# A change to a kernel

A Trainium2 kernel in raw Bass. Each change is traced through the code before it is run; then its result is given, and at the end why.

## The inputs

From the reference program:

~~~python
kernel_name = 'mk_flamingo_gated_d1_seqx_r4_3b7e6b'
~~~

The reference program's inputs, by name, type and shape:

~~~text
x: float32 [32, 112, 256]
ctx_1024: float32 [32, 375, 256]
g_xattn: float32 [1]
g_ffn: float32 [1]
L0_xattn_Wq: float32 [256, 256]
L0_xattn_bq: float32 [256]
L0_xattn_Wk: float32 [256, 256]
L0_xattn_bk: float32 [256]
L0_xattn_Wv: float32 [256, 256]
L0_xattn_bv: float32 [256]
L0_xattn_Wo: float32 [256, 256]
L0_xattn_bo: float32 [256]
L0_ffn_w_router: float32 [8, 256]
L0_ffn_w1: float32 [8, 256, 352]
L0_ffn_w2: float32 [8, 352, 256]
L0_ffn_w3: float32 [8, 256, 352]
~~~

## The kernel

This version passes the check below. Parts that the changes do not touch are left out, as marked.

~~~python
import concourse.bass as bass
from concourse import mybir
from concourse.alu_op_type import AluOpType as ALU
from contextlib import ExitStack
def flamingo(nc, x, ctx_kv, g_xattn, g_ffn, Wq, bq, Wk, bk, Wv, bv, Wo, bo, w_router, w1, w2, w3, out):
    f32, f32r, i32, bf16 = mybir.dt.float32, mybir.dt.float32r, mybir.dt.int32, mybir.dt.bfloat16
    ACT, AX = mybir.ActivationFunctionType, mybir.AxisListType
    B, SQ, EMB = x.shape
    SK = ctx_kv.shape[2]
    HEADS, HD = 16, EMB // 16
    KC = 3
    KW = SK // KC
    P = 128
    DC = EMB // P
    PAIRS = HEADS // 2
    SKP = SK + 1
    QW = 2 * SQ
    KQ = SKP + QW
    LN_EPS = 1e-5
    ONE_ROW = 96
    NSLOT = 3
    NX = 16
    GB = 4
    NG = B // GB
    NE, _, F = w1.shape
    TOK = B * SQ
    TOP = 2
    FC = (F + P - 1) // P
    TILES = TOP * TOK // P + NE - 1
    PER_E = TOK // P
    ROWS = (NE * PER_E + NE) * P
    EARLY, SNAP = 28, 4
    TW = 64
    NS = 3
    NXG, NY = 6, 4
    NI, NIS, GATE = 16, 8, 19
    xn_dram = nc.dram_tensor("xn_scratch", (TOK + P, EMB), f32, kind="Internal").ap()
    table = nc.dram_tensor("slot_table", (ROWS, 2), i32, kind="Internal").ap()
    ctx = ExitStack()
    late = ExitStack()
    with ctx, late:
        def sb(name, shape, dt=f32):
            return ctx.enter_context(nc.sbuf_tensor(name, shape, dt))
        def sem(name):
            return ctx.enter_context(nc.semaphore(name))
# ... lines 46 to 62 left out
        KLO, QHI, KHI, QLO = 0, SKP, KQ, KQ + SKP
        v_sb = sb("v_sb", [KW, NSLOT, KC, HEADS, HD + 1])
        negmax = sb("negmax", [SQ, 2, 2, 4])
        negmax_t = sb("negmax_t", [8, 2, SQ], f32r)
        NP = 14
# ... lines 68 to 71 left out
        lg = sb("lg", [SQ, 2, GB, NE])
# ... lines 73 to 76 left out
        both = sb("both", [SQ, GB, NE], bf16)
# ... lines 78 to 84 left out
        before, ones = sb("before", [SQ, SQ], bf16), sb("ones", [SQ, SQ], bf16)
# ... lines 86 to 89 left out
        n_tiles, n_rest, ct_a, ct_b, n_gap = (sb(n, [1, NE]) for n in ("n_tiles", "n_rest", "ct_a", "ct_b", "n_gap"))
# ... lines 91 to 102 left out
        split = late.enter_context(nc.sbuf_tensor("split", [P, 2, DC, 2 * KQ], f32r))
        stack = late.enter_context(nc.sbuf_tensor("stack", [ONE_ROW + 1, NSLOT, PAIRS, KQ], f32r))
        late.close()
        w3_lo, w3_hi = sb("w3_lo", [P, NE, F]), sb("w3_hi", [P, NE, F])
        w2_sb = sb("w2_sb", [P, FC, NE, EMB])
# ... lines 108 to 110 left out
        ps = ctx.enter_context(nc.psum_tensor("ps", [P, 8, 512], f32))
        WARM = 56
        MAXB, EXPB, PVB, BA, BB_, BC = 0, 2, 4, 5, 6, 7
        XTB, AB, BB, HTB, YB = 0, 1, 2, 3, 4
# ... lines 115 to 133 left out
        s_max_ps, s_max, s_nm_ps, s_nm_t = (sem(n) for n in ("s_max_ps", "s_max", "s_nm_ps", "s_nm_t"))
# ... lines 135 to 139 left out
        s_xn2, s_xn2_ps, s_xn2_t, s_lg_ps, s_lg = (sem(n) for n in ("s_xn2", "s_xn2_ps", "s_xn2_t", "s_lg_ps", "s_lg"))
        s_xn2st = [sem(f"s_xn2st{n}") for n in range(GB)]
        s_wr_ps, s_wr_t = sem("s_wr_ps"), sem("s_wr_t")
        s_shift, s_rexp, s_both, s_cum, s_rank = (sem(n) for n in ("s_shift", "s_rexp", "s_both", "s_cum", "s_rank"))
# ... lines 144 to 147 left out
        s_tot, s_map = sem("s_tot"), sem("s_map")
        s_w13, s_w2 = sem("s_w13"), sem("s_w2")
# ... lines 150 to 154 left out
        FIRST, LAST = -3, B
        MAX_IN = (0, 1, 2, 3, 5, 7, 9, 10)
        MAP_AT = [(GB * SNAP + n, k) for n, k in ((8, 2), (8, 5), (9, 1), (9, 2), (9, 5), (11, 2), (11, 5), (12, 2), (12, 5), (13, 1), (13, 2), (13, 5))]
        SPARE = 32 * DC + 16 * (B - GB * (SNAP + 1))
        LG, RK, CT = 384, 400, 440
        UNITS = [list(range(n, n + GB)) for n in range(0, B, GB)]
        NU = len(UNITS)
        def routed_in(i):
            if i == B - 1:
                return NU - 2
            return (i - 6) // GB if i >= 6 and (i - 6) % GB == 0 and (i - 6) // GB < NU - 2 else None
        def settled_in(i):
            return (i - 7) // GB if i >= 7 and (i - 7) % GB == 0 and (i - 7) // GB < NU - 2 else None
        def placed_before(u):
            return TOP * sum(len(UNITS[n]) for n in range(u % 2, u, 2))
        def placed(n, g):
            return 16 * TOP * sum(len(UNITS[u]) for u in range(g, n, 2))
        def wait(eng, s, v):
            if v > 0:
                eng.wait_ge(s, v)
        def place_of(n):
            return (n - B) % NSLOT
        def max_banks(c, t):
            if c == 0 and t % 2:
                return EXPB, EXPB + 1
            return (BB_, BC) if c == B - 1 and t in (3, 5) else (MAXB, MAXB + 1)
        def stacked(n):
            return 256 * (n // NSLOT + 1) - (96 if n % NSLOT == 0 else 0)
        def live(n):
            return n if 0 <= n < B else None
        def raw_of(b):
            return ctx_raw[:, :, :] if b >= NSLOT else staged[1][:, DC * SK * b:DC * SK * b + DC * SK].rearrange("p (c s) -> p c s", c=DC)
        def xrow(n):
            return xa[:, n % NX, :]
        def bc_e(ap):
            return ap.rearrange("p (b o) -> p b o", o=1).broadcast_to([SQ, GB, NE])
        def bc_b(ap):
            return ap.rearrange("p (o e) -> p o e", o=1).broadcast_to([SQ, GB, NE])
        block = ctx.enter_context(nc.Block())
        @block.sync
        def _(sp):
            def load_ctx(b):
                if b > NSLOT:
                    sp.wait_ge(s_clo, b)
                sp.dma_start(raw_of(b), ctx_kv[b, :, :].rearrange("(c p) s -> p c s", p=P)).then_inc(s_ctx[b % NSLOT], 16)
            def load_x(g):
                if g >= 4:
                    wait(sp, s_xn2, GB * (g - 3))
                    for n in range(GB):
                        wait(sp, s_x2st[n], 16 * (g - 3))
                sp.dma_start(xa[:, GB * g % NX:GB * g % NX + GB, :], x[GB * g:GB * g + GB, :, :].rearrange("b q d -> q b d")).then_inc(s_x[g % 4], 16)
# ... lines 206 to 208 left out
            sp.dma_start(wk_raw, Wk.rearrange("(k p) n -> p k n", p=P)).then_inc(s_wk, 16)
            sp.dma_start(bq_sb[:, :], bq.rearrange("(k p) -> p k", p=P), allow_slow_non_contiguous=True).then_inc(s_wq, 16)
            sp.dma_start(bk_sb[:, :], bk.rearrange("(k p) -> p k", p=P), allow_slow_non_contiguous=True).then_inc(s_wk, 16)
            sp.dma_start(wv_raw, Wv.rearrange("(k p) n -> p k n", p=P)).then_inc(s_wv, 16)
            load_ctx(1)
            load_ctx(2)
            def store_x2(b):
                wait(sp, s_st2, b + 1)
                sp.dma_start(out[SQ * b:SQ * b + SQ, :], xrow(b)).then_inc(s_x2st[b % GB], 16)
            def store_xn2(r):
                if r == GB * (SNAP + 1):
                    sp.wait_ge(s_spare, SPARE)
                sp.wait_ge(s_xn2 if r < B - 1 else s_xn2_end, min(r + 1, B - 1) if r < B - 1 else 1)
                sp.dma_start(xn_dram[SQ * r:SQ * r + SQ, :], xn2[:, r % GB, :]).then_inc(s_xn2st[r % GB], 16)
            def load_idx(t):
                at = sp.value_load(s_idx[0:1, t:t + 1], min_val=0, max_val=ROWS // P - 1)
                wait(sp, s_idx_in[t % NIS], 16 * (t // NIS))
                sp.dma_start(idx[:, t % NI, :], table.rearrange("(t p) c -> t p c", p=P)[bass.ds(at, 1), :, :].rearrange("t p c -> p (t c)")
                             ).then_inc(s_idx_in[t % NIS], 16)
            for i in range(FIRST, LAST + 1):
                s, a = live(i + 2), live(i + 3)
                if i == LAST - 2:
                    sp.wait_ge(s_map, 1)
                    for g in range(2):
                        sp.wait_ge(s_scat[g], placed(SNAP + 1, g))
                    sp.sem_inc(s_met_sp, 1)
                if a is not None and NSLOT - 1 <= a < B - 1:
                    load_ctx(a + 1)
                if s is not None:
# ... lines 238 to 241 left out
                    def from_high(g):
                        rows, pr = slice(32 * g, 32 * g + 32), slice(DC * g, DC * g + DC)
                        sp.dma_start(dst[0:32, pr, 0:SKP], src[rows, :, KHI:KHI + SKP]).then_inc(s_stack[s % NSLOT], 16)
                        sp.dma_start(dst[0:32, pr, SKP:KQ], src[rows, :, QHI:QHI + QW]).then_inc(s_stack[s % NSLOT], 16)
                    def from_low(g):
                        rows, pr = slice(32 * g, 32 * g + 32), slice(DC * g, DC * g + DC)
                        sp.dma_start(dst[32:64, pr, :], src[rows, :, KLO:KLO + KQ]).then_inc(s_stack[s % NSLOT], 16)
                        sp.dma_start(dst[64:96, pr, :], src[rows, :, KHI:KHI + KQ]).then_inc(s_stack[s % NSLOT], 16)
# ... lines 250 to 257 left out
                    else:
# ... lines 259 to 261 left out
                        for g in range(4):
                            from_high(g)
                            from_low(g)
                if live(i - 2) is not None:
                    store_x2(i - 2)
                if live(i - 3) is not None:
                    store_xn2(i - 3)
                if i == -1:
# ... lines 270 to 272 left out
                if i == 1:
                    sp.wait_ge(s_pad, 2)
                    sp.dma_start(table.rearrange("(p n) c -> p (n c)", n=256), pad_tab[:, :, :, :].rearrange("p a b c -> p (a b c)")).then_inc(s_tab0, 16)
                    for n in range(DC):
                        sp.dma_start(out[TOK:TOK + P, P * n:P * n + P], ident[:, :]).then_inc(s_spare, 16)
                        sp.dma_start(xn_dram[TOK:TOK + P, P * n:P * n + P], ident[:, :]).then_inc(s_spare, 16)
                for n in range(GB * (SNAP + 1) + 2 * i - 2, GB * (SNAP + 1) + 2 * i) if 1 <= i <= (B - GB * (SNAP + 1)) // 2 else ():
                    sp.dma_start(xn_dram[SQ * n:SQ * n + SQ, :], x[n, :, :]).then_inc(s_spare, 16)
                if i == 3:
                    sp.wait_ge(s_tab0, 16)
                for n in (2 * i - 6, 2 * i - 5) if 3 <= i < 8 else (i + 2,) if 8 <= i < 14 else ():
                    sp.dma_start(w1_sb[:, n // NE, n % NE, :], w1[n % NE, P * (n // NE):P * (n // NE) + P, :]).then_inc(s_w13, 16)
                if i >= 7 and i % GB == 3 and (i + 9) // GB < NG:
                    load_x((i + 9) // GB)
                if i == LAST - 2:
                    sp.wait_ge(s_stack[(B - 1) % NSLOT], stacked(B - 1))
                    sp.wait_ge(s_w13, 16 * DC * NE)
                    for e in range(NE):
                        sp.dma_start(w3_lo[:, e, :], w3[e, 0:P, :]).then_inc(s_w13, 16)
                    sp.wait_ge(s_exp_ps, 12 * (B - 2) + 6)
                    sp.wait_ge(s_nmrow[0][(B - 1) % NSLOT], 32 * ((B - 1) // NSLOT + 1))
                    for e in range(NE):
                        if e == 3:
                            sp.wait_ge(s_exp_ps, 12 * (B - 1))
                        sp.dma_start(w3_hi[:, e, :], w3[e, P:2 * P, :]).then_inc(s_w13, 16)
                    for t in range(4):
                        load_idx(t)
                if i == LAST - 1:
                    sp.wait_ge(s_nmrow[1][(B - 1) % NSLOT], 32 * ((B - 1) // NSLOT + 1))
                    for c in range(FC):
                        n = min(P, F - P * c)
                        sp.dma_start(w2_sb[0:n, c, :, :], w2[:, P * c:P * c + n, :].rearrange("e p d -> p e d")).then_inc(s_w2, 16)
                    for t in range(4, NI):
                        load_idx(t)
            store_xn2(B - 2)
            store_x2(B - 1)
            store_xn2(B - 1)
            for t in range(TILES):
                sp.wait_ge(s_add[t % NIS], 16 * (t // NIS + 1))
                sp.sem_inc(s_done, 1)
                if t + NI < EARLY:
                    load_idx(t + NI)
                if t == GATE:
                    sp.wait_ge(s_map, 2)
                    for g in range(2):
                        sp.wait_ge(s_scat[g], placed(NU, g))
                    sp.sem_inc(s_met_sp, 1)
                    for n in range(EARLY, NI + GATE - 3):
                        load_idx(n)
                elif t > GATE and t + NI - 4 < TILES:
                    load_idx(t + NI - 4)
        @block.gpsimd
        def _(gp):
            gp.memset(ident[:, :], 0.0).then_inc(s_ident, 1)
# ... lines 327 to 336 left out
            for m in (KLO, KHI):
                last = gp.memset(split[:, :, :, m + SK:m + SKP].bitcast(f32), 0.0)
            last.then_inc(s_split0, 1)
            gp.wait_ge(s_split0, 1)
# ... lines 341 to 345 left out
            gp.wait_ge(s_msk, 1)
            def nm_rows(c, half):
                wait(gp, s_nm_t, 2 * c + half + 1)
                wait(gp, s_exp_ps, 12 * (c - NSLOT + 1))
                gp.sem_inc(s_met_gp, 1)
                dst = stack[ONE_ROW:ONE_ROW + 1, place_of(c), 4 * half:4 * half + 4, :].bitcast(f32)
                for h in range(2):
                    gp.dma_start(dst[:, :, SKP + SQ * h:SKP + SQ * h + SQ],
                                 negmax_t[4 * h:4 * h + 4, half, :].bitcast(f32)).then_inc(s_nmrow[half][c % NSLOT], 16)
            def stack_first():
                src, dst = split[:, 0, :, :].bitcast(f32), stack[:, place_of(0), :, :].bitcast(f32)
# ... lines 357 to 367 left out
            def place(u, j, k):
                gp.wait_ge(s_slots, u + 1)
                gp.sem_inc(s_met_gp, 1)
                gp.indirect_dma_start(table, bass.IndirectOffsetOnAxis(ap=slots_i[:, u % 2, GB * k + j:GB * k + j + 1], axis=0),
                                      pay[:, UNITS[u][j], k, :], None).then_inc(s_scat[u % 2], 16)
            def ctx_low(a):
                gp.wait_ge(s_chi, a + 1)
                gp.wait_ge(s_clo, a)
                gp.tensor_tensor(ctx_l[:, a % NSLOT, :, 0:SK], raw_of(a),
                                 ctx_h[:, a % NSLOT, :, 0:SK].bitcast(f32), ALU.subtract).then_inc(s_clo, 1)
            def queries(a):
                gp.wait_ge(s_q_raw, a + 1)
# ... lines 380 to 450 left out
            def stored(n_batches):
                for n in range(GB):
                    gp.wait_ge(s_xn2st[n], 16 * (n_batches // GB))
                    gp.wait_ge(s_x2st[n], 16 * (n_batches // GB))
                gp.sem_inc(s_met_gp, 1)
            def gather(t):
                gp.wait_ge(s_idx_in[t % NIS], 16 * (t // NIS + 1))
                wait(gp, s_xg_ps, t - NXG + 1)
                gp.sem_inc(s_met_gp, 1)
                gp.indirect_dma_start(xg[:, t % NXG, :], None, xn_dram, bass.IndirectOffsetOnAxis(ap=idx[:, t % NI, 0:1], axis=0)
                                      ).then_inc(s_xg[t % NXG], 16)
            def add(t):
                if t > 0:
                    done = gp.value_load(w_idx[0:1, t:t + 1], min_val=1, max_val=TILES)
                    gp.wait_ge(s_done, done)
                gp.wait_ge(s_y, t + 1)
                gp.sem_inc(s_met_gp, 1)
                gp.indirect_dma_start(out, bass.IndirectOffsetOnAxis(ap=idx[:, t % NI, 0:1], axis=0), y[:, t % NY, :], None,
                                      compute_op=ALU.add).then_inc(s_add[t % NIS], 16)
            AHEAD = 4
# ... lines 471 to 485 left out
        def _(act):
            def load_x(g):
                act.dma_start(xa[:, GB * g:GB * g + GB, :], x[GB * g:GB * g + GB, :, :].rearrange("b q d -> q b d")).then_inc(s_x[g], 16)
            def load_out_weights(g):
                for m in range(2):
                    act.dma_start(wo_sb[64 * g + 32 * m:64 * g + 32 * m + 32, :, :],
                                  Wo.rearrange("(m k g r) n -> m g r k n", m=2, k=2, g=2)[m, g, :, :, :]).then_inc(s_wo, 16)
                    act.dma_start(bv_col[64 * g + 32 * m:64 * g + 32 * m + 32, :],
                                  bv.rearrange("(m k g r) -> m g r k", m=2, k=2, g=2)[m, g, :, :], allow_slow_non_contiguous=True).then_inc(s_bv, 16)
            act.dma_start(gates_in[:, 0:1], g_xattn.rearrange("(a b) -> a b", a=1).broadcast_to([SQ, 1])).then_inc(s_gate, 16)
            act.dma_start(gates_in[:, 1:2], g_ffn.rearrange("(a b) -> a b", a=1).broadcast_to([SQ, 1])).then_inc(s_gate, 16)
# ... lines 497 to 499 left out
            def root1(g):
                act.wait_ge(s_half1, g + 1)
                act.activation(lnv1[:, :], half1[:, :], ACT.Ln, scale=-2.0).then_inc(s_ln1, 1)
                act.wait_ge(s_ln1, g + 1)
                act.activation(lnr1[:, :], lnv1[:, :], ACT.Exp, scale=-0.5).then_inc(s_rs1, 1)
            def turned(t):
                act.wait_ge(s_xg_ps, t + 1)
                wait(act, s_b, t - NS + 1)
                act.activation(xg_t[:, t % NS, :, :], ps[:, XTB, 0:DC * P], ACT.Copy).then_inc(s_xg_t, 1)
            def root2(r):
                act.wait_ge(s_half2, r + 1)
                act.activation(lnv2[:, :], half2[:, :], ACT.Ln, scale=-2.0).then_inc(s_ln2, 1)
                act.wait_ge(s_ln2, r + 1)
                act.activation(lnr2[:, :], lnv2[:, :], ACT.Exp, scale=-0.5).then_inc(s_rs2, 1)
            def route_exp(u):
                act.wait_ge(s_shift, u + 1)
                act.activation(r_exp[:, :], r_exp[:, :], ACT.Exp).then_inc(s_rexp, 1)
            def value_out(s, ch, bank):
                act.wait_ge(s_v_ps, KC * s + ch + 1)
                if ch == 0:
                    wait(act, s_pv, 4 * (s - NSLOT + 1))
                act.activation(v_sb[:, s % NSLOT, ch, :, 0:HD], ps[0:KW, bank, 0:EMB].rearrange("p (h d) -> p h d", d=HD), ACT.Copy).then_inc(s_v, 1)
            def ctx_high(a):
                act.wait_ge(s_ctx[a % NSLOT], 16 * (a // NSLOT + 1))
                wait(act, s_v_ps, KC * (a - NSLOT + 1))
                act.activation(ctx_h[:, a % NSLOT, :, 0:SK], raw_of(a), ACT.Copy).then_inc(s_chi, 1)
            act.wait_ge(s_x[0], 16)
            load_out_weights(0)
# ... lines 528 to 532 left out
            def step(i):
# ... lines 534 to 536 left out
                for k in range(12):
# ... lines 538 to 543 left out
                    if k == 10 and r is not None:
                        act.wait_ge(s_xn2_ps, r + 1)
                        wait(act, s_lg_ps, r - GB + 1)
                        act.activation(xn2_t[:, r % GB, :, :], ps[:, BC, 0:DC * SQ], ACT.Copy).then_inc(s_xn2_t, 1)
                    if b is not None:
# ... lines 549 to 565 left out
                    if k == 3 and a is not None:
                        act.wait_ge(s_xn_ps, a + 1)
                        wait(act, s_q_ps, a)
                        act.activation(xn_t[:, :, :], ps[:, BB_, P:P + DC * SQ], ACT.Copy).then_inc(s_xn_t, 1)
                    if k in ((7, 9) if i == FIRST else (4, 9)) and a is not None:
                        m = k // 9
                        act.wait_ge(s_k_ps, DC * a + m + 1)
                        if a >= 2:
                            act.wait_ge(s_stack[(a - 2) % NSLOT], stacked(a - 2))
                        act.activation(split[:, a % 2, m, KHI:KHI + SK], ps[:, BB_ if m else BC, 0:SK], ACT.Identity, bias=bk_sb[:, m:m + 1]).then_inc(s_khi, 1)
                    if k == 6 and a is not None:
                        act.wait_ge(s_q_ps, a + 1)
# ... lines 578 to 600 left out
                    if k == 10 and i == B - 1:
                        turned(0)
            def negmax_out(c, half, bank):
                act.wait_ge(s_nm_ps, 2 * c + half + 1)
                if c > 0:
                    act.wait_ge(s_nmrow[half][(c - 1) % NSLOT], 32 * ((c - 1) // NSLOT + 1))
                act.activation(negmax_t[:, half, :], ps[0:8, bank, 0:SQ], ACT.Copy).then_inc(s_nm_t, 1)
            def third_batch():
                value_out(0, 2, BC)
                act.wait_ge(s_xn_ps, 3)
                act.activation(xn_t[:, :, :], ps[:, BB_, P:P + DC * SQ], ACT.Copy).then_inc(s_xn_t, 1)
                act.wait_ge(s_q_ps, 3)
                act.wait_ge(s_qhi, 2)
# ... lines 614 to 618 left out
                for m in range(DC):
                    act.wait_ge(s_k_ps, 2 * DC + m + 1)
                    act.activation(split[:, 0, m, KHI:KHI + SK], ps[:, BB_ if m else BC, 0:SK], ACT.Identity, bias=bk_sb[:, m:m + 1]).then_inc(s_khi, 1)
            for i in range(FIRST, LAST):
                step(i)
# ... lines 624 to 627 left out
            def attention_out(e):
                act.wait_ge(s_pv, 4 * e + 4)
                act.wait_ge(s_ot_ps, e)
                act.activation(pv_t[:, :, :], ps[:, PVB, 0:4 * SQ], ACT.Copy).then_inc(s_pv_t, 1)
            def out_turned(e):
                act.wait_ge(s_on_ps, e + 1)
                act.wait_ge(s_o_ps, e)
                act.activation(o_t[:, :, :], ps[:, BA, 0:DC * SQ], ACT.Copy).then_inc(s_o_t, 1)
            def norm_turned(r):
                act.wait_ge(s_xn2_ps, r + 1)
                act.wait_ge(s_lg_ps, r - GB + 1)
                act.activation(xn2_t[:, r % GB, :, :], ps[:, BC, 0:DC * SQ], ACT.Copy).then_inc(s_xn2_t, 1)
            root2(B - 2)
            route_exp(NU - 2)
            for t in range(TILES + 1):
# ... lines 643 to 648 left out
                if t > 0:
                    act.wait_ge(s_h_ps, t)
                    wait(act, s_y_ps, t - 1)
                    act.activation(h_t[:, :, :], ps[:, HTB, 0:FC * P], ACT.Copy).then_inc(s_h_t, 1)
                if t == 3:
                    norm_turned(B - 1)
                if t + 1 < TILES:
                    turned(t + 1)
                if t == 0:
                    norm_turned(B - 2)
                if t == 1:
                    out_turned(B - 1)
                if t == 2:
                    act.preload_act_table_set("natural_log_exp_and_others")
                    root2(B - 1)
                if t == 4:
                    act.preload_act_table_set("natural_log_exp_and_others")
                    route_exp(NU - 1)
        @block.vector
        def _(dve):
            chain = [0]
            def link(ins):
                chain[0] += 1
                ins.then_inc(s_link, 1)
                dve.wait_ge(s_link, chain[0])
            def ctx_low(a):
                dve.wait_ge(s_chi, a + 1)
                dve.tensor_tensor(ctx_l[:, a, :, 0:SK], raw_of(a), ctx_h[:, a, :, 0:SK].bitcast(f32),
                                  ALU.subtract).then_inc(s_clo, 1)
            def weight_low(raw, low, high, n):
                dve.wait_ge(s_whi, n)
                dve.tensor_tensor(low[:, :, :], raw, high[:, :, :].bitcast(f32), ALU.subtract).then_inc(s_wlo, 1)
            def rows_of(g, rows):
                dve.wait_ge(s_x[g % 4], 16 * (g // 4 + 1))
                for n in rows:
                    last = dve.bn_stats(st1[:, n, :], xrow(GB * g + n))
                link(last)
                for n in rows:
                    last = dve.bn_aggr(mv1[:, g % 2, n, :], st1[:, n, :])
                if GB - 1 in rows:
                    link(last)
                    halve1(g)
            def halve1(g):
                dve.tensor_scalar(half1[:, :], mv1[:, g % 2, :, 1], LN_EPS, -0.5, ALU.add, ALU.mult).then_inc(s_half1, 1)
            def polish1(g):
                dve.wait_ge(s_rs1, g + 1)
                link(dve.tensor_tensor(lnt1[:, :], lnr1[:, :], lnr1[:, :], ALU.mult))
                link(dve.tensor_tensor(lnt1[:, :], lnt1[:, :], half1[:, :], ALU.mult))
                dve.scalar_tensor_tensor(out=rstd1[:, g % 2, :], in0=lnt1[:, :], scalar=1.5, in1=lnr1[:, :], op0=ALU.add,
                                         op1=ALU.mult).then_inc(s_rstd1, 1)
                dve.wait_ge(s_rstd1, g + 1)
            def polish2(r):
                dve.wait_ge(s_rs2, r + 1)
                link(dve.tensor_tensor(lnt2[:, :], lnr2[:, :], lnr2[:, :], ALU.mult))
                link(dve.tensor_tensor(lnt2[:, :], lnt2[:, :], half2[:, :], ALU.mult))
                dve.scalar_tensor_tensor(out=rstd2[:, r % 2:r % 2 + 1], in0=lnt2[:, :], scalar=1.5, in1=lnr2[:, :], op0=ALU.add,
                                         op1=ALU.mult).then_inc(s_rstd2, 1)
            def route(u, part):
                n = len(UNITS[u])
                first, nn = UNITS[u][0], n * NE
                lgu, eq, lg2 = lg[:, u % 2, 0:n, :], r_eq[:, 0:n, :], r_lg2[:, 0:n, :]
                top, top2, col, inv = r_max[:, 0:n], r_max2[:, 0:n], r_col[:, 0:n], r_inv[:, 0:n]
                bothu = both[:, 0:n, :]
                expu, exp2 = r_exp[:, 0:nn].rearrange("p (b e) -> p b e", e=NE), r_exp[:, GB * NE:GB * NE + n]
                def over_e(ap):
                    return ap.rearrange("p (b o) -> p b o", o=1).broadcast_to([SQ, n, NE])
                def over_b(ap):
                    return ap.rearrange("p (o e) -> p o e", o=1).broadcast_to([SQ, n, NE])
                if part == 0:
                    link(dve.tensor_reduce(top, lgu, axis=AX.X, op=ALU.max))
                    link(dve.tensor_tensor(eq, lgu, over_e(top), ALU.is_equal))
                    link(dve.tensor_tensor(eq, eq, over_b(first_e[:, :]), ALU.mult))
                    link(dve.tensor_reduce(col, eq, axis=AX.X, op=ALU.max))
                    link(dve.tensor_tensor(r_mask[:, 0, 0:n, :], eq, over_e(col), ALU.is_equal))
                    link(dve.scalar_tensor_tensor(out=lg2, in0=r_mask[:, 0, 0:n, :], scalar=-1e30, in1=lgu, op0=ALU.mult, op1=ALU.add))
# ... lines 724 to 782 left out
            def step(i):
                e, c, a = live(i - 1), live(i + 1), live(i + 3) if i != -1 else None
                r = i - 2 if 0 <= i - 2 < B - 1 else None
                routed = routed_in(i)
                settled = settled_in(i)
                for k in range(12):
# ... lines 789 to 800 left out
                        ctx_low(2)
                    if k == 0 and a is not None and i > FIRST + 1:
                        wait(dve, s_xn_ps, a)
                        dve.tensor_scalar(xn[:, :], xrow(a), mv1[:, a // GB % 2, a % GB, 0:1], rstd1[:, a // GB % 2, a % GB:a % GB + 1],
                                          ALU.subtract, ALU.mult).then_inc(s_xn, 1)
                    if k == 4 and e is not None:
                        dve.wait_ge(s_ot_ps, e + 1)
                        heads = ps[0:SQ, BA, :].rearrange("p (h c) -> p h c", c=32)
                        dve.reciprocal(rsum[:, :], heads[:, :, HD]).then_inc(s_rsum, 1)
                        dve.wait_ge(s_rsum, e + 1)
                        wait(dve, s_on_ps, e)
                        dve.tensor_tensor(o_nat[:, :].rearrange("p (h d) -> p h d", d=HD), heads[:, :, 0:HD],
                                          rsum[:, :].rearrange("p (h o) -> p h o", o=1).broadcast_to([SQ, HEADS, HD]), ALU.mult).then_inc(s_o_nat, 1)
                    if k == 10 and e is not None:
                        dve.wait_ge(s_o_ps, e + 1)
                        dve.wait_ge(s_xb, e + 1)
                        dve.scalar_tensor_tensor(out=xrow(e), in0=ps[0:SQ, BA, 0:EMB], scalar=tanh_g[:, 0:1], in1=xrow(e),
                                                 op0=ALU.mult, op1=ALU.add).then_inc(s_x2, 1)
                    if k in (5, 10) and a is not None:
                        m = k // 10
                        dve.wait_ge(s_khi, DC * a + m + 1)
                        dve.scalar_tensor_tensor(out=split[:, a % 2, m, KLO:KLO + SK], in0=ps[:, BB_ if m else BC, 0:SK], scalar=bk_sb[:, m:m + 1],
                                                 in1=split[:, a % 2, m, KHI:KHI + SK].bitcast(f32), op0=ALU.add,
                                                 op1=ALU.subtract).then_inc(s_klo, 1)
                    if k in MAX_IN and c is not None:
                        t = MAX_IN.index(k)
                        half, p4 = t // 4, t % 4
                        dve.wait_ge(s_max_ps, 8 * c + t + 1)
                        if p4 == 0:
                            wait(dve, s_nm_ps, 2 * c + half - 1)
                        m1, m2 = max_banks(c, t)
                        dve.tensor_reduce(negmax[:, half, :, p4], ps[0:SQ, m1:m2 + 1, 0:SK], axis=AX.X, op=ALU.max, negate=True).then_inc(s_max, 1)
                    if k == 10 and e is not None:
                        dve.wait_ge(s_x2, e + 1)
                        dve.bn_stats(st2[:, :], xrow(e)).then_inc(s_st2, 1)
                    if k == 5 and i == -1:
                        dve.wait_ge(s_tanh, 1)
                        dve.wait_ge(s_bo, 16)
                        link(dve.tensor_scalar(bo_gated[:, :], bo_sb, tanh_g[:, 0:1], None, ALU.mult))
                        dve.wait_ge(s_bv, 64)
                        for n in range(DC):
                            last = dve.tensor_scalar(o_t[:, n, :], head_rows[:, 0:1].broadcast_to([P, SQ]), 0.0, bv_col[:, n:n + 1], ALU.mult, ALU.add)
                        last.then_inc(s_bvb, 1)
                    if k == 9 and i == -1:
                        dve.wait_ge(s_bo_ps, 1)
                        dve.scalar_tensor_tensor(out=bo_gated[:, :], in0=ps[0:SQ, BA, 0:EMB], scalar=tanh_g[:, 0:1], in1=bo_gated[:, :],
                                                 op0=ALU.mult, op1=ALU.add).then_inc(s_bog, 1)
                    if k == 1 and r is not None:
                        polish2(r)
                    if k == 5 and i % GB == 0 and 1 <= i // GB + 1 < NG:
                        polish1(i // GB + 1)
                    if i == -2 and k == 8:
                        rows_of(1, (0, 1))
                    if i == -1 and k == 11:
                        rows_of(1, (2, 3))
                    if i >= 0 and i % GB == 1 and (i + 7) // GB < NG and k == 1:
                        rows_of((i + 7) // GB, (0, 1))
                    if i >= 0 and i % GB == 3 and (i + 5) // GB < NG and k in (1, 2):
                        rows_of((i + 5) // GB, (k + 1,))
                    if k == 11 and e is not None:
                        dve.wait_ge(s_st2, e + 1)
                        wait(dve, s_xn2, e - 1)
                        link(dve.bn_aggr(mv2[:, e % 2, :], st2[:, :]))
                        dve.tensor_scalar(half2[:, :], mv2[:, e % 2, 1:2], LN_EPS, -0.5, ALU.add, ALU.mult).then_inc(s_half2, 1)
                    if k == 11 and i == GB * SNAP + 7:
                        dve.wait_ge(s_tot, 1)
                        link(dve.tensor_copy(n_rest[:, :], ps[0:1, BB_, CT:CT + NE]))
                    if (i, k) in MAP_AT:
                        early_map(MAP_AT.index((i, k)))
                    if k == 11 and r is not None:
                        dve.wait_ge(s_lg_ps, r + 1)
                        dve.tensor_copy(lg[:, r // GB % 2, r % GB, :], ps[0:SQ, BB_, LG:LG + NE]).then_inc(s_lg, 1)
                    if routed is not None and k == (2 if i == B - 1 else 1):
                        dve.wait_ge(s_lg, GB * routed + GB)
                        route(routed, 0)
                    if routed is not None and k == (5 if i == B - 1 else 2):
                        route(routed, 1)
                    if routed is not None and k == 5:
                        route(routed, 6)
                    if i == B - 1 and k == 8:
                        route(routed, 2)
                    if routed is not None and k == 11:
                        route(routed, 3)
                    if settled is not None and k == 1:
                        route(settled, 2)
                    if settled is not None and k == 5:
                        route(settled, 4)
                    if settled_in(i - 1) is not None and k == 1:
                        route(settled_in(i - 1), 7)
                        route(settled_in(i - 1), 5)
                if i == -2:
                    for m in range(DC):
                        dve.wait_ge(s_khi, 2 * DC + m + 1)
                        dve.scalar_tensor_tensor(out=split[:, 0, m, KLO:KLO + SK], in0=ps[:, BB_ if m else BC, 0:SK], scalar=bk_sb[:, m:m + 1],
                                                 in1=split[:, 0, m, KHI:KHI + SK].bitcast(f32), op0=ALU.add, op1=ALU.subtract).then_inc(s_klo, 1)
                if i == 2:
                    dve.wait_ge(s_iota, 1)
# ... lines 898 to 903 left out
            def counted(of, limits):
                counts = of.rearrange("p (e o) -> p e o", o=1).broadcast_to([1, NE, PER_E])
                link(dve.tensor_tensor(n_cmp[:, :, :], counts, limits[:, :].rearrange("p (o n) -> p o n", o=1).broadcast_to([1, NE, PER_E]), ALU.is_gt))
            def partial(src, part):
                old, new = (ct_a, ct_b) if part % 2 else (ct_b, ct_a)
                if part == 0:
                    link(dve.tensor_copy(ct_a[:, :], src[:, :]))
                else:
                    d = 1 << part - 1
                    dve.tensor_copy(new[:, 0:d], old[:, 0:d])
                    link(dve.tensor_tensor(new[:, d:NE], old[:, d:NE], old[:, 0:NE - d], ALU.add))
            def summed(src):
                for part in range(4):
                    partial(src, part)
                return ct_b
            def over_t(ap, n):
                return ap.rearrange("p (o e) -> p o e", o=1).broadcast_to([1, n, NE])
            def compared(ends, n, at):
                link(dve.tensor_tensor(e_cmp[:, 0:n, :], over_t(ends, n), at[:, 0:n].rearrange("p (t o) -> p t o", o=1).broadcast_to([1, n, NE]), ALU.is_le))
            def scaled(out, factors, n):
                link(dve.tensor_tensor(out[:, 0:n, :], e_cmp[:, 0:n, :], over_t(factors, n), ALU.mult))
            def added(out, parts, n):
                link(dve.tensor_reduce(out[:, 0:n], parts[:, 0:n, :], axis=AX.X, op=ALU.add))
            def early_map(part):
                n = EARLY
                if part == 0:
                    counted(n_rest[:, :], floors)
                    link(dve.tensor_reduce(n_tiles[:, :], n_cmp[:, :, :], axis=AX.X, op=ALU.add))
                if part in (1, 2):
                    partial(n_tiles, 2 * part - 2)
                    partial(n_tiles, 2 * part - 1)
                if part == 3:
                    link(dve.tensor_scalar(taken_c[:, :], ct_b[:, :], float(EARLY), None, ALU.min))
                    dve.memset(taken[:, NE:NE + 1], 0.0)
                if part == 4:
                    dve.tensor_copy(taken[:, 0:1], taken_c[:, 0:1])
                    link(dve.tensor_tensor(taken[:, 1:NE], taken_c[:, 1:NE], taken_c[:, 0:NE - 1], ALU.subtract))
                    link(dve.tensor_scalar(n_gap[:, :], taken[:, 0:NE], -1.0, float(PER_E), ALU.mult, ALU.add))
                if part == 5:
                    compared(taken_c[:, :], n, tile_no)
                if part == 6:
                    added(e_tile, e_cmp, n)
                    dve.tensor_copy(e_idx[:, 0:n], e_tile[:, 0:n])
                if part == 7:
                    scaled(e_mul, n_gap[:, :], n)
                if part == 8:
                    added(s_tile, e_mul, n)
                if part == 9:
                    scaled(e_mul, taken[:, 0:NE], n)
                    link(dve.tensor_tensor(s_tile[:, 0:n], s_tile[:, 0:n], tile_no[:, 0:n], ALU.add))
                if part == 10:
                    added(w_tile, e_mul, n)
                    dve.tensor_copy(s_idx[:, 0:n], s_tile[:, 0:n])
                if part == 11:
                    link(dve.tensor_scalar(w_tile[:, 0:n], w_tile[:, 0:n], 1.0, None, ALU.max))
                    dve.tensor_copy(w_idx[:, 0:n], w_tile[:, 0:n]).then_inc(s_map, 1)
            def late_map(part):
                rest = TILES - EARLY
                if part == 0:
                    dve.wait_ge(s_tot, 2)
                    counted(ps[0:1, BC, 0:NE], thresh)
                    link(dve.tensor_reduce(n_tiles[:, :], n_cmp[:, :, :], axis=AX.X, op=ALU.add))
# ... lines 966 to 989 left out
            def heads_out(e):
                dve.wait_ge(s_ot_ps, e + 1)
                heads = ps[0:SQ, BA, :].rearrange("p (h c) -> p h c", c=32)
                dve.reciprocal(rsum[:, :], heads[:, :, HD]).then_inc(s_rsum, 1)
                dve.wait_ge(s_rsum, e + 1)
                dve.wait_ge(s_on_ps, e)
                dve.tensor_tensor(o_nat[:, :].rearrange("p (h d) -> p h d", d=HD), heads[:, :, 0:HD],
                                  rsum[:, :].rearrange("p (h o) -> p h o", o=1).broadcast_to([SQ, HEADS, HD]), ALU.mult).then_inc(s_o_nat, 1)
            def residual(e):
                dve.wait_ge(s_o_ps, e + 1)
                dve.wait_ge(s_xb, e + 1)
                dve.scalar_tensor_tensor(out=xrow(e), in0=ps[0:SQ, BA, 0:EMB], scalar=tanh_g[:, 0:1], in1=xrow(e),
                                         op0=ALU.mult, op1=ALU.add).then_inc(s_x2, 1)
                dve.wait_ge(s_x2, e + 1)
                dve.bn_stats(st2[:, :], xrow(e)).then_inc(s_st2, 1)
                dve.wait_ge(s_st2, e + 1)
                dve.wait_ge(s_xn2, e - 1)
                link(dve.bn_aggr(mv2[:, e % 2, :], st2[:, :]))
                dve.tensor_scalar(half2[:, :], mv2[:, e % 2, 1:2], LN_EPS, -0.5, ALU.add, ALU.mult).then_inc(s_half2, 1)
            def last_norm(r):
                polish2(r)
                dve.wait_ge(s_rstd2, r + 1)
                dve.wait_ge(s_xn2_ps, r - GB + 1)
                dve.wait_ge(s_xn2st[r % GB], 16 * (r // GB))
                dve.tensor_scalar(xn2[:, r % GB, :], xrow(r), mv2[:, r % 2, 0:1], rstd2[:, r % 2:r % 2 + 1], ALU.subtract, ALU.mult).then_inc(s_xn2_end, 1)
            def take_logits(r):
                dve.wait_ge(s_lg_ps, r + 1)
                dve.tensor_copy(lg[:, r // GB % 2, r % GB, :], ps[0:SQ, BB_, LG:LG + NE]).then_inc(s_lg, 1)
            for i in range(FIRST, LAST):
                step(i)
            polish2(B - 2)
            for t in range(TILES + 1):
# ... lines 1022 to 1035 left out
                if t == 3:
                    take_logits(B - 1)
                    dve.wait_ge(s_lg, B)
                    route(NU - 1, 0)
                if t > 0:
# ... lines 1041 to 1059 left out
        def _(pe):
# ... lines 1061 to 1063 left out
            def exps(b, k):
# ... lines 1065 to 1067 left out
                if k == 0 and b == 0:
                    pe.wait_ge(s_max, 8)
                if k % 6 == 0:
                    pe.wait_ge(s_nmrow[k // 6][b % NSLOT], 32 * (b // NSLOT + 1))
# ... lines 1072 to 1091 left out
            def maxes(c, t):
# ... lines 1093 to 1096 left out
                if c == B - 1 and t in (3, 4, 5, 6):
                    if t == 3:
                        pe.wait_ge(s_v, KC * B)
                        pe.wait_ge(s_nm_t, 2 * B - 2)
                    pe.wait_ge(s_max, 8 * c + t - 1)
                else:
                    wait(pe, s_max, 8 * c + t - (1 if c == 0 else 0))
                for h in range(2):
                    last = pe.matmul(ps[0:SQ, max_banks(c, t)[h], 0:SKP], stack[0:ONE_ROW, place_of(c), t, SKP + SQ * h:SKP + SQ * h + SQ],
                                     stack[0:ONE_ROW, place_of(c), t, 0:SKP], start=True, stop=True)
                last.then_inc(s_max_ps, 1)
            def value_proj(s, ch, bank):
                for j, (c, w) in enumerate(((ctx_h, wv_h), (ctx_l, wv_h), (ctx_h, wv_l))):
                    for n in range(DC):
                        last = pe.matmul(ps[0:KW, bank, 0:EMB], c[:, s % NSLOT, n, KW * ch:KW * ch + KW], w[:, n, :],
                                         start=(j + n == 0), stop=(j + n == DC + 1))
                last.then_inc(s_v_ps, 1)
            def key_proj(a, m, bank):
                for j, (w, c) in enumerate(((wk_h, ctx_h), (wk_l, ctx_h), (wk_h, ctx_l))):
                    for n in range(DC):
                        last = pe.matmul(ps[:, bank, 0:SKP], w[:, n, P * m:P * m + P], c[:, a % NSLOT, n, :],
                                         start=(j + n == 0), stop=(j + n == DC + 1))
                last.then_inc(s_k_ps, 1)
            def negmax_turn(c, half, bank):
                pe.wait_ge(s_max, 8 * c + 4 * half + 4)
                pe.transpose(ps[0:8, bank, 0:SQ], negmax[:, half, :, :].rearrange("p a b -> p (a b)"), ident[0:SQ, 0:SQ]).then_inc(s_nm_ps, 1)
            def turn2(r, bank):
                for m in range(DC):
                    last = pe.transpose(ps[:, bank, SQ * m:SQ * m + SQ], xn2[:, r % GB, P * m:P * m + P], ident[0:SQ, 0:SQ])
                last.then_inc(s_xn2_ps, 1)
            def logits(r, bank, col):
                pe.wait_ge(s_xn2_t, r + 1)
                for m in range(DC):
                    last = pe.matmul(ps[0:SQ, bank, col:col + NE], xn2_t[:, r % GB, m, :], wr_t[:, m, :], start=(m == 0), stop=(m == DC - 1))
                last.then_inc(s_lg_ps, 1)
            def ranks(u, bank):
                n = len(UNITS[u])
# ... lines 1134 to 1147 left out
            def step(i):
# ... lines 1149 to 1152 left out
                for k in range(12):
                    if k == 1 and (a is not None or b is not None):
                        if i >= 3:
                            pe.wait_ge(s_lg, i - 2)
                            if settled_in(i) is not None:
                                pe.wait_ge(s_slot, settled_in(i) + 1)
# ... lines 1159 to 1257 left out
                    if k == 9 and r is not None:
# ... lines 1259 to 1265 left out
                        if i == B - 2:
                            pe.wait_ge(s_max, 8 * (B - 1) + 6)
                        turn2(r, BC)
                    if k == 9 and e is not None:
# ... lines 1270 to 1275 left out
                    if k == 10 and i == B - 1:
                        pe.wait_ge(s_max, 8 * B)
                        turn_rows(0)
                    if k == 11 and s is not None:
# ... lines 1280 to 1284 left out
                    if k == 11 and r is not None:
# ... lines 1286 to 1289 left out
                        else:
                            pe.wait_ge(s_lg, i - 2)
                        if routed is not None:
                            ranks(routed, BB_)
                        logits(r, BB_, LG)
                        if i == GB * SNAP + 7:
                            pe.wait_ge(s_cum, SNAP + 1)
                            pe.matmul(ps[0:1, BB_, CT:CT + NE], ones[:, 0:1], cum[:, SNAP % 2, :], start=True, stop=True).then_inc(s_tot, 1)
            def turn_rows(t):
                pe.wait_ge(s_xg[t % NXG], 16 * (t // NXG + 1))
                wait(pe, s_xg_t, t)
                for k in range(DC):
                    last = pe.transpose(ps[:, XTB, P * k:P * k + P], xg[:, t % NXG, P * k:P * k + P], ident[:, :])
                last.then_inc(s_xg_ps, 1)
# ... lines 1304 to 1326 left out
            def attention_out(e):
                pe.wait_ge(s_x2, e)
                pe.wait_ge(s_pv_t, e + 1)
                for g in range(4):
                    last = pe.transpose(ps[0:SQ, BA, P * g:P * g + P], pv_t[:, g, :], ident[:, :])
                last.then_inc(s_ot_ps, 1)
            def out_turned(e):
                pe.wait_ge(s_o_nat, e + 1)
                for m in range(DC):
                    last = pe.transpose(ps[:, BA, SQ * m:SQ * m + SQ], o_nat[:, P * m:P * m + P], ident[0:SQ, 0:SQ])
                last.then_inc(s_on_ps, 1)
            def out_proj(e):
                pe.wait_ge(s_o_t, e + 1)
                for n in range(DC):
                    last = pe.matmul(ps[0:SQ, BA, 0:EMB], o_t[:, n, :], wo_sb[:, n, :], start=(n == 0), stop=(n == DC - 1))
                last.then_inc(s_o_ps, 1)
            def total():
                pe.wait_ge(s_cum, NU)
                pe.matmul(ps[0:1, BC, 0:NE], ones[:, 0:1], cum[:, (NU - 1) % 2, :], start=True, stop=True).then_inc(s_tot, 1)
            pe.wait_ge(s_map, 1)
            pe.wait_ge(s_hpad, 1)
            def inner(t, w, bank, e, s):
                for k in range(DC):
                    last = pe.matmul(ps[:, bank, 0:F], xg_t[:, t % NS, k, :], w[k][:, bass.ds(e, 1), :].rearrange("p e f -> p (e f)"),
                                     start=(k == 0), stop=(k == DC - 1))
                last.then_inc(s, 1)
            e_m = None
            for t in range(TILES + 1):
# ... lines 1355 to 1395 left out
                if t == 1:
                    out_turned(B - 1)
                    pe.wait_ge(s_slot, NU - 1)
                    pe.wait_ge(s_lg, B - 2)
                    logits(B - 2, BB_, LG)
                if t == 3:
                    pe.wait_ge(s_lg, B - 1)
                    logits(B - 1, BB_, LG)
                if o >= 0:
                    if o == 0:
                        pe.wait_ge(s_w2, 16 * FC)
                        pe.wait_ge(s_pv_t, B)
                    pe.wait_ge(s_h_t, o + 1)
# ... lines 1409 to 1414 left out
_INS = ['x', 'ctx_1024', 'g_xattn', 'g_ffn', 'L0_xattn_Wq', 'L0_xattn_bq', 'L0_xattn_Wk', 'L0_xattn_bk', 'L0_xattn_Wv',
        'L0_xattn_bv', 'L0_xattn_Wo', 'L0_xattn_bo', 'L0_ffn_w_router', 'L0_ffn_w1', 'L0_ffn_w2', 'L0_ffn_w3']
def kernel(**inputs):
# ... lines 1418 to 1422 left out
    for name in _INS:
# ... lines 1424 to 1428 left out
        args.append(nc.dram_tensor(f"in_{name}_dram", a.shape, mybir.dt.from_np(a.dtype), kind="ExternalInput").ap())
    b, q, d = inputs['x'].shape
    args.append(nc.dram_tensor("out_0_dram", (b * q + 128, d), mybir.dt.float32, kind="ExternalOutput").ap())
# ... lines 1432 to 1435 left out
~~~

## The check

Each version is built for the chip and then run in the instruction-level simulator with its race detector on. The run must end, and the outputs must be finite and agree with the reference within bounds. A version can fail by a data race, a semaphore race, a deadlock, NaN or inf, wrong values, a read of memory that it has not written, or a refusal by the build. The simulator fills memory that was never written with NaN and refuses most reads of bytes that still belong to an earlier tile.

## Change 1, to the kernel above

~~~diff
--- before.py
+++ after.py
@@ -295,11 +295,12 @@
                         if e == 3:
                             sp.wait_ge(s_exp_ps, 12 * (B - 1))
                         sp.dma_start(w3_hi[:, e, :], w3[e, P:2 * P, :]).then_inc(s_w13, 16)
+                    sp.dma_start(w2_sb[:, 0, :, :], w2[:, 0:P, :].rearrange("e p d -> p e d")).then_inc(s_w2, 16)
                     for t in range(4):
                         load_idx(t)
                 if i == LAST - 1:
                     sp.wait_ge(s_nmrow[1][(B - 1) % NSLOT], 32 * ((B - 1) // NSLOT + 1))
-                    for c in range(FC):
+                    for c in range(1, FC):
                         n = min(P, F - P * c)
                         sp.dma_start(w2_sb[0:n, c, :, :], w2[:, P * c:P * c + n, :].rearrange("e p d -> p e d")).then_inc(s_w2, 16)
                     for t in range(4, NI):
@@ -671,6 +672,13 @@
                 chain[0] += 1
                 ins.then_inc(s_link, 1)
                 dve.wait_ge(s_link, chain[0])
+            def maximum(c, t):
+                half, p4 = t // 4, t % 4
+                dve.wait_ge(s_max_ps, 8 * c + t + 1)
+                if p4 == 0:
+                    wait(dve, s_nm_ps, 2 * c + half - 1)
+                m1, m2 = max_banks(c, t)
+                dve.tensor_reduce(negmax[:, half, :, p4], ps[0:SQ, m1:m2 + 1, 0:SK], axis=AX.X, op=ALU.max, negate=True).then_inc(s_max, 1)
             def ctx_low(a):
                 dve.wait_ge(s_chi, a + 1)
                 dve.tensor_tensor(ctx_l[:, a, :, 0:SK], raw_of(a), ctx_h[:, a, :, 0:SK].bitcast(f32),
@@ -822,14 +830,8 @@
                         dve.scalar_tensor_tensor(out=split[:, a % 2, m, KLO:KLO + SK], in0=ps[:, BB_ if m else BC, 0:SK], scalar=bk_sb[:, m:m + 1],
                                                  in1=split[:, a % 2, m, KHI:KHI + SK].bitcast(f32), op0=ALU.add,
                                                  op1=ALU.subtract).then_inc(s_klo, 1)
-                    if k in MAX_IN and c is not None:
-                        t = MAX_IN.index(k)
-                        half, p4 = t // 4, t % 4
-                        dve.wait_ge(s_max_ps, 8 * c + t + 1)
-                        if p4 == 0:
-                            wait(dve, s_nm_ps, 2 * c + half - 1)
-                        m1, m2 = max_banks(c, t)
-                        dve.tensor_reduce(negmax[:, half, :, p4], ps[0:SQ, m1:m2 + 1, 0:SK], axis=AX.X, op=ALU.max, negate=True).then_inc(s_max, 1)
+                    if k in MAX_IN and c is not None and (k > 0 or c == 0):
+                        maximum(c, MAX_IN.index(k))
                     if k == 10 and e is not None:
                         dve.wait_ge(s_x2, e + 1)
                         dve.bn_stats(st2[:, :], xrow(e)).then_inc(s_st2, 1)
@@ -857,6 +859,11 @@
                         rows_of((i + 7) // GB, (0, 1))
                     if i >= 0 and i % GB == 3 and (i + 5) // GB < NG and k in (1, 2):
                         rows_of((i + 5) // GB, (k + 1,))
+                    if k == 11 and r is not None:
+                        dve.wait_ge(s_lg_ps, r + 1)
+                        dve.tensor_copy(lg[:, r // GB % 2, r % GB, :], ps[0:SQ, BB_, LG:LG + NE]).then_inc(s_lg, 1)
+                    if k == 11 and i >= -1 and live(i + 2) is not None:
+                        maximum(i + 2, 0)
                     if k == 11 and e is not None:
                         dve.wait_ge(s_st2, e + 1)
                         wait(dve, s_xn2, e - 1)
@@ -867,9 +874,6 @@
                         link(dve.tensor_copy(n_rest[:, :], ps[0:1, BB_, CT:CT + NE]))
                     if (i, k) in MAP_AT:
                         early_map(MAP_AT.index((i, k)))
-                    if k == 11 and r is not None:
-                        dve.wait_ge(s_lg_ps, r + 1)
-                        dve.tensor_copy(lg[:, r // GB % 2, r % GB, :], ps[0:SQ, BB_, LG:LG + NE]).then_inc(s_lg, 1)
                     if routed is not None and k == (2 if i == B - 1 else 1):
                         dve.wait_ge(s_lg, GB * routed + GB)
                         route(routed, 0)
~~~

### Trace

1. The diff, hunk by hunk.
 - SP, `i == LAST - 2`: the DMA of `w2_sb[:, 0, :, :]` is issued after the `w3_hi` loads, increment `s_w2` by 16.
 - SP, `i == LAST - 1`: the loop becomes `range(1, FC)`.
 - DVE: new helper `maximum(c, t)`, touching `negmax`, `s_max_ps`, `s_nm_ps`, `s_max` and the max banks.
 - DVE step: the inline block becomes a call, skipped at k = 0 unless c == 0.
 - DVE k == 11: the `lg` copy moves ahead of `bn_aggr`, and `maximum(i + 2, 0)` is added after it.
 - DVE k == 11: the old `lg` copy, after `n_rest` and `early_map`, is removed.

2. Sizes. The w1 loads give n = 0..15, which is DC*NE with DC = 2, so NE = 8 and EMB = 256. `MAP_AT` reaches step 29, and the w1, spare and tile constants fit B = 32, taken as the working value. No buffer grows.

3. Is the `w2` count still right? Base: FC DMAs, 16 each. Now 1 + (FC - 1) DMAs. The printed consumer is `pe.wait_ge(s_w2, 16 * FC)`, the full total, so no partial count selects a chunk. The slice 0:P equals the old n when F >= P.

4. Does the early `w2` chunk hit live bytes? `w2_sb` is allocated after `late.close()`, so it may lie on `split` or `stack`. The DMA follows `sp.wait_ge(s_stack[...], stacked(B - 1))`, after which `split` has been copied, and `sp.wait_ge(s_exp_ps, 12 * (B - 1))`, after which batches 0..B-2 have finished their exps. `place_of(B-1)` = 2, `place_of(B-2)` = 1, `place_of(B-3)` = 0, so places 0 and 1 are free.

5. Place 2 remains. The lost wait is `s_nmrow[1][(B - 1) % NSLOT]`. It covers the row DMA into place 2, but exps(B-1) read that place after the same semaphore, and the old w2 load had no wait for those exps. An overlap of chunk 0 with place 2 would therefore have raced before the change. Chunk 0 must end below place 2, and the dropped wait guards none of its bytes. Completion order among the DMAs does not matter, because their destinations are disjoint.

6. Trips of the hoisted reduction. i = -1: k = 0 runs `maximum(0, 0)`, k = 10 runs t = 7, k = 11 runs `maximum(1, 0)`. i = 0: k = 0 is skipped, k = 1 runs t = 1. Middle, i = 15: k = 11 runs c = 17. i = 29: k = 11 runs c = 31; i = 30: i + 2 = 32 is not live. i = -2 is excluded. Each c gets eight reductions in order 0..7, and `s_max` still rises by one through 8c + t + 1.

7. Is `negmax[:, 0, :, 0]` overwritten too early? `maximum(c, 0)` waits for `s_nm_ps` >= 2c - 1. For c = 17 that is 33, the half-0 transpose of batch 16. Its inputs, t = 0..3, were reduced by k = 3 of the same step. The read of the old half 0 is finished.

8. Are the banks safe? For c > 0, t = 0 uses MAXB and MAXB + 1. PE's `maxes(c, 1)` waits for s_max >= 8c + 1, which the moved reduction still raises. The operands are unchanged: one PSUM input, fp32 output in SBUF.

9. Can the earlier wait close a cycle? DVE now needs `maxes(i + 2, 0)` before `half2`, `n_rest`, the k = 11 `route(..., 3)` and the next `xn`. Does `ranks(routed, BB_)` need part 3? PE runs `ranks` before `logits`, and in the base the DVE `lg` copy waits for those logits before part 3. So it does not.

10. Does `logits(r)` need `half2(e)`, now behind it? r = i - 2 and e = i - 1. xn2(r) comes from `polish2(r)` at k = 1, whose half2 was made in the previous step. No cycle is printed there. PE's k = 1 gate in the next step needs s_lg >= i - 2 of that step, and the moved copy supplies it before `maximum`. The positions of PE's `maxes(c, 0)` call and of ACT's `root2` call in their steps are left out, so nothing more can be established on this point.

11. Stack for the earlier maxes: SP stages s = i + 2 in step i, before its `store_x2` and `store_xn2` waits. At i = 15 it stages 17, the batch reduced at k = 11. `split` for 17 was made in step 14. The k = 11 wait therefore needs no later DVE product by this route.

12. What did the old `lg` copy promise by coming last? At i = GB*SNAP + 7 = 23, r = 21. Base order: n_rest copy from `ps[0:1, BB_, CT:CT + NE]`, linked, then lg copy raising s_lg to 22. PE step 24, k = 1, waits for s_lg >= 22, which implied that the n_rest read was complete. Now s_lg = 22 comes before that read, so the gate no longer covers it.

13. Does PE write BB_ in step 24 before the n_rest read ends? The Trainium skill (PSUM page) says that two engines on one bank and quadrant collide even at different columns. ACT at k = 3 reads `ps[:, BB_, P:P + DC * SQ]` as the transposed xn. That transpose consumes xn(27), which DVE writes at step 24, k = 0, after `link(dve.tensor_copy(n_rest...))` has completed. A wait for s_xn would order this write after the read. K half m = 1, also in BB_, takes no operand that DVE makes at k = 11 of step 23, but ACT takes it only at k = 9. Whether a projection precedes the xn transpose in BB_ lies in omitted step lines.

14. `s_tot` itself: PE issues the tot matmul in step 23 after the logits, before any step-24 work. `maximum(25, 0)` ahead of the s_tot wait blocks nothing that PE needs for it.

15. `bn_aggr` after `maximum` keeps its waits on `s_st2` and `s_xn2`; `half2` is still written before the next step's `polish2`. The `lg` slot is read by `route` under an explicit wait.

16. Weighing. No printed line shows a failure. The riskiest access is the n_rest read of BB_ at step 23, which has lost its s_lg cover; the data path n_rest copy, xn(27), xn transpose appears to order it, provided that this transpose is PE's first use of BB_. A possible bank race ranks next, then a possible hang through unseen PE or ACT placement. The forecast is a pass with moderate confidence.

Verdict before the run: it passes the check (chance of passing: 64 in 100).

### Result

The version failed with a data race.

~~~text
PsumBankConflict: PSUM bank conflict (core 0): DVE READ(ps) and the earlier PE WRITE(ps) both use PSUM bank 6, partitions 0-31, and nothing orders them: the earlier instruction is PE instruction #3452 and engine DVE is only synchronized with PE instructions through #3451.
Prior Instruction I-15267 :  PE Matmult wait:S[s_cum]>=5 out=[dt.float32@ps_set+3512:[[4096, 1], [1, 8]]] in=[dt.bfloat16@cum_set:[[16, 112], [1, 8]], dt.bfloat16@ones_set:[[112, 112], [1, 1]]] start_tensor_calc=True stop_tensor_calc=True tile_size=(128, 32) tile_position=(0, 0)  update:S[s_tot]++1
Current Instruction I-9397 : DVE TensorCopy wait:S[s_lg_ps]>=22 out=[dt.float32@lg_set+40:[[64, 112], [1, 8]]] in=[dt.float32@ps_set+3456:[[4096, 112], [1, 8]]]  update:S[s_lg]++1
~~~

## Trying a fix

The DVE line is the `lg` copy of r = 21, at step 23: it waits for `s_lg_ps` >= 22 and reads 3456 = 6 * 512 + 384, `LG` in `BB_`. The PE line is the total matmul, raising `s_tot`, at 3512 = 6 * 512 + 440, `CT` of that bank. PE issues it after `logits`, so `s_lg_ps` covers #3451 only. Before the change, `dve.wait_ge(s_tot, 1)` preceded this copy; moving the copy ahead removed that order. Step 14 asked only about blocking.

A repair must order the total before the copy. It should also finish the `n_rest` read before `s_lg` reaches 22, the release that step 12 saw weakened. Moving the whole `n_rest` block ahead supplies both; moving the wait alone would supply only the first. The other printed `lg` copy, `take_logits`, was not moved.

~~~diff
--- before.py
+++ after.py
@@ -860,4 +860,7 @@
                     if i >= 0 and i % GB == 3 and (i + 5) // GB < NG and k in (1, 2):
                         rows_of((i + 5) // GB, (k + 1,))
+                    if k == 11 and i == GB * SNAP + 7:
+                        dve.wait_ge(s_tot, 1)
+                        link(dve.tensor_copy(n_rest[:, :], ps[0:1, BB_, CT:CT + NE]))
                     if k == 11 and r is not None:
                         dve.wait_ge(s_lg_ps, r + 1)
@@ -870,7 +873,4 @@
                         link(dve.bn_aggr(mv2[:, e % 2, :], st2[:, :]))
                         dve.tensor_scalar(half2[:, :], mv2[:, e % 2, 1:2], LN_EPS, -0.5, ALU.add, ALU.mult).then_inc(s_half2, 1)
-                    if k == 11 and i == GB * SNAP + 7:
-                        dve.wait_ge(s_tot, 1)
-                        link(dve.tensor_copy(n_rest[:, :], ps[0:1, BB_, CT:CT + NE]))
                     if (i, k) in MAP_AT:
                         early_map(MAP_AT.index((i, k)))
~~~

At step 23 DVE waits for the total, completes the `n_rest` read through `link`, and only then copies `lg` and raises `s_lg`, as in the passing kernel. The total needs `s_cum` >= 5, which the passing kernel also awaited at this place, and nothing in `bn_aggr`, so a new cycle is unlikely. Counts do not change. The remaining risk is a later fault that this one hid: the early `w2` chunk's memory or the last steps' hoisted maxima. Chance of passing: 84 in 100.

The patched version passed the check.

The run confirms that the patched version passes the check; it was not run on a chip. The patch cures the fault and keeps the hoisted reductions and the early `w2` chunk. It gives up, at step 23, the `lg` copy's start ahead of the total. "A repair must order the total before the copy" is too strong: a PE wait for `s_lg` >= 22 before the total would order them too. No run tested the need to move the `n_rest` read. The lines that raise `s_cum` are left out, so the statement that the total needs nothing in `bn_aggr` rests on the patched run, which ended.

## Why change 1 failed

The deciding rule is the PSUM page's in the Trainium skill: a TensorE write and a VectorE read of one bank and quadrant at once collide even on disjoint columns. A wait on the earlier matmul's increment says nothing of the next matmul in the same queue.

A chip raises `PSUM_COLLISION`, and the read may return wrong logits, whenever the two accesses overlap in time. How often they would was not run.

The trace in hindsight. Step 14 went wrong. It placed the matmul correctly ("PE issues the tot matmul in step 23 after the logits") but asked only whether `maximum(25, 0)` could block it, and never paired that write with the moved `lg` read. Step 13 had already stated the rule for one bank at different columns.

Step 12 asked what coming last had promised, but followed only later PE writes and missed that the `lg` copy itself lost the `s_tot` wait. The printed PE lines, `logits(r, BB_, LG)` followed by the `s_tot` matmul, set beside `dve.wait_ge(s_lg_ps, r + 1)`, showed it before the run. Step 16 was therefore false in saying that no printed line shows a failure, and it ranked the `n_rest` read as the riskiest access when the fault was in the moved `lg` read.

The second suspicion, from steps 12 and 13, was that `s_lg` = 22 no longer covers the `n_rest` read. The patched version does not have it: the linked `n_rest` copy again comes before the `lg` copy. Whether it would have failed alone was not run.

To carry over. When a PSUM access on one engine is moved above a wait, list every access that another engine makes to that bank and quadrant, at other columns too and including those that occur in a single loop trip, and check that something still orders each of them with the moved access.
